# A change to a kernel

A Trainium2 kernel in raw Bass. Each change is traced through the code before it is run; then its result is given, and at the end why.

## The inputs

From the reference program:

~~~python
kernel_name = 'mk_hybrid_d2_jaxref_r8_6a40ac'
~~~

The reference program's inputs, by name, type and shape:

~~~text
L0_attn_a_x: float32 [1, 2048, 128]
L0_attn_a_W_r: float32 [128, 128]
L0_attn_a_W_k: float32 [128, 128]
L0_attn_a_W_v: float32 [128, 128]
L0_attn_a_W_w: float32 [128, 128]
L0_attn_a_W_o: float32 [128, 128]
L0_attn_a_u: float32 [16, 8]
L0_attn_a_tm_r: float32 [128]
L0_attn_a_tm_k: float32 [128]
L0_attn_a_tm_v: float32 [128]
L0_attn_a_tm_w: float32 [128]
L0_attn_a_ln_w: float32 [8]
L0_attn_a_ln_b: float32 [8]
L0_attn_b_W_qkv: float32 [384, 128]
L0_attn_b_W_out: float32 [128, 128]
L0_ffn_Wg: float32 [128, 8]
L0_ffn_bg: float32 [8]
L0_ffn_W1: float32 [8, 128, 256]
L0_ffn_b1: float32 [8, 256]
L0_ffn_W2: float32 [8, 256, 128]
L0_ffn_b2: float32 [8, 128]
L1_attn_a_W_q: float32 [128, 128]
L1_attn_a_W_k: float32 [128, 128]
L1_attn_a_W_v: float32 [128, 128]
L1_attn_a_b_q: float32 [128]
L1_attn_a_b_k: float32 [128]
L1_attn_a_b_v: float32 [128]
L1_attn_b_wq: float32 [128, 1024]
L1_attn_b_wk_down: float32 [128, 64]
L1_attn_b_wv_down: float32 [128, 64]
L1_attn_b_wk_up: float32 [32, 128]
L1_attn_b_wv_up: float32 [32, 128]
L1_attn_b_wo: float32 [1024, 128]
L1_ffn_W1: float32 [128, 512]
L1_ffn_b1: float32 [512]
L1_ffn_W2: float32 [512, 128]
L1_ffn_b2: float32 [128]
L1_ffn_ln_gamma: float32 [128]
L1_ffn_ln_beta: float32 [128]
L1_ffn_Wr: float32 [128, 8]
L1_ffn_br: float32 [8]
~~~

## The kernel

This version passes the check below. Parts that the changes do not touch are left out, as marked.

~~~python
from contextlib import ExitStack
import numpy as np
import concourse.bass as bass
from concourse import mybir
F32 = mybir.dt.float32
BF16 = mybir.dt.bfloat16
I32 = mybir.dt.int32
ALU = mybir.AluOpType
ACT = mybir.ActivationFunctionType
AX = mybir.AxisListType
RADD = bass.bass_isa.ReduceOp.add
P = 128
T = 2048
NT = T // P
CH = 512
NC = T // CH
TPC = CH // P
# ... lines 18 to 36 left out
class Chain:
    def __init__(self, eng, sem, base=0):
        self.eng, self.sem, self.base, self.n = eng, sem, base, 0
# ... lines 40 to 42 left out
    def wait(self):
        self.eng.wait_ge(self.sem, self.base + self.n)
# ... lines 45 to 47 left out
class Kernel:
# ... lines 49 to 51 left out
        sb = self.sb
# ... lines 53 to 71 left out
        self.PS = ctx.enter_context(nc.psum_tensor("PS", [P, 8, CH], F32))
    def sb(self, name, shape, dt=F32, ctx=None):
        return (ctx or self.ctx).enter_context(self.nc.sbuf_tensor("sb_" + name, shape, dt))
    def sem(self, name):
        self.n_sem += 1
        return self.ctx.enter_context(self.nc.semaphore(name))
    def bank(self, b, cols=CH):
        return self.PS[:, b, 0:cols]
N_CST = 5 + 8 + 2
class NormMemory:
    def __init__(self, k):
# ... lines 83 to 86 left out
        self.uses = 0
# ... lines 88 to 92 left out
        self.steps = k.sem("ln_steps")
class ExpertsMemory:
    def __init__(self, k):
        self.hid = [k.sem(f"hid{b}") for b in range(4)]
        self.hid_used = [k.sem(f"hid_used{b}") for b in range(4)]
        self.out = [k.sem(f"expert{b}") for b in range(2)]
        self.out_used = [k.sem(f"expert_used{b}") for b in range(2)]
        self.ready = k.sem("experts_ready")
# ... lines 101 to 114 stand in the diff
        self.read = k.sem("logits_read")
        self.shifted = k.sem("logits_shifted")
        self.exps = k.sem("router_exps")
        self.steps = k.sem("router_steps")
        self.uses = self.step_count = 0
# ... lines 120 to 123 left out
class LayerNorm(Stage):
    def __init__(self, k, src, dst, dst_t, src_ready, gamma=None, beta=None, banks=(0, 1, 2, 3)):
        self.k, self.src, self.dst, self.dst_t = k, src, dst, dst_t
        self.src_ready, self.gamma, self.beta, self.banks = src_ready, gamma, beta, banks
        self.mem = k.ln_mem
        self.use = self.mem.uses
# ... lines 130 to 132 left out
    def statistics(self, v, n, tiles):
        for i in range(tiles):
            v.bn_stats(self.mem.stats[:, bass.ds(n + i, 1), :], self.src[:, bass.ds(n + i, 1), :]) \
                .then_inc(self.mem.steps, 1)
# ... lines 137 to 141 left out
    def vector(self, v):
        m, first = self.mem, self.use * (NT + 1)
# ... lines 144 to 147 left out
        for n in range(NT):
            v.wait_ge(m.steps, first + n + 1)
            ins = v.bn_aggr(m.mv[:, n, :], m.stats[:, n, :])
        ins.then_inc(m.moments, 1)
        v.wait_ge(m.deviation, self.use + 1)
        v.reciprocal(m.rstd[:, :], m.sd[:, :]).then_inc(m.steps, 1)
        v.wait_ge(m.steps, first + NT + 1)
# ... lines 155 to 168 left out
    def scalar(self, s):
        m = self.mem
        s.wait_ge(m.moments, self.use + 1)
        s.activation(m.sd[:, :], m.mv[:, :, 1], ACT.Sqrt, bias=self.k.eps[:, :]).then_inc(m.deviation, 1)
        for c in range(NC):
            s.wait_ge(m.turned, self.chunk_ready(c))
            out = self.dst_t[:, 1 + c * CH:1 + (c + 1) * CH]
            if self.gamma is None:
                s.activation(out, self.k.bank(self.banks[c]), ACT.Copy).then_inc(m.ready, 1)
# ... lines 178 to 180 left out
class Setup(Stage):
    STEPS = 13
    def __init__(self, k):
        self.k = k
        sb = k.sb
        nc = k.nc
        self.loaded = k.sem("loaded")
# ... lines 188 to 190 left out
        self.steps = k.sem("setup_steps")
# ... lines 192 to 195 left out
        k.w0 = sb("w0", [P, 8, 256])
        k.w0b = sb("w0b", [P, 8, 2, P])
# ... lines 198 to 213 left out
        k.wkv = sb("wkv", [P, 2, 64])
        k.wc = sb("wc", [P, 8, 32])
        k.wy = sb("wy", [P, 2, P])
        self.n_zeroed = 5
    def alloc(self, ctx):
        sb = lambda n, sh, dt=F32: self.k.sb(n, sh, dt, ctx)
        self.k.wT = sb("wT", [P, 5, P])
        self.k.wvrep = sb("wvrep", [P, 8, P])
        self.rows = sb("rows", [32, P])
# ... lines 223 to 234 left out
    def loads(self):
# ... lines 236 to 253 left out
        early, out = out, []
# ... lines 255 to 276 left out
    def sync(self, sp):
        sp.dma_start(self.k.X[:, :, :], self.k.d["L0_attn_a_x"][0].rearrange("(n p) d -> p n d", p=P)) \
            .then_inc(self.loaded_x, 16)
        early, rest = self.loads()
        for dst, src in early:
            sp.dma_start(dst, src).then_inc(self.loaded, 16)
        for dst, src in rest:
            sp.dma_start(dst, src).then_inc(self.loaded_rest, 16)
# ... lines 285 to 291 left out
    def tensor(self, pe):
        k = self.k
        pe.wait_ge(self.loaded, self.n_loaded)
# ... lines 295 to 298 left out
        pe.transpose(k.PS[:, 5, P:P + 32], self.rows[:, :], k.cst[0:32, 0:32]).then_inc(self.turned[1], 1)
# ... lines 300 to 350 left out
        for ins_, _ in self.groups():
# ... lines 352 to 374 left out
        for _, out in self.groups():
# ... lines 376 to 398 left out
def split_rows(ch, v, full, rest, part, out, k):
    for r in range(3):
        src = full if r == 0 else rest
# ... lines 402 to 411 left out
        sb = k.sb
        self.steps = k.sem("perturb_steps")
# ... lines 414 to 419 left out
        self.below = sb("pbelow", [P, 2, 2, CH])
# ... lines 421 to 444 left out
        for out, src in ((self.a[:, 0, :], k.w1[:, 0, :]), (self.a[:, 1, :], w2), (self.ab[:, :], k.b1[:, 0, :]),
                         (self.ac[:, :], k.b1col[:, 0:1])):
# ... lines 447 to 478 left out
        for i, (a, src, out) in enumerate(((self.a[:, 0, :], k.w1[:, 0, :], k.w1[:, 1, :]),
                                           (self.a[:, 1, :], w2, k.w1b[:, 1, :, :].rearrange("p m d -> p (m d)")),
                                           (self.ab[:, :], k.b1[:, 0, :], k.b1[:, 1, :]),
                                           (self.ac[:, :], k.b1col[:, 0:1], k.b1col[:, 1:2]))):
# ... lines 483 to 505 left out
        self.perturb = perturb
# ... lines 507 to 511 left out
class Rwkv(Stage):
# ... lines 513 to 518 left out
        self.projected = s("projected")
# ... lines 520 to 538 left out
        self.steps = s("steps")
        self.zeroed = s("zeroed")
    def alloc(self, ctx):
        sb = lambda n, sh: self.k.sb("rw_" + n, sh, ctx=ctx)
# ... lines 543 to 679 left out
    def tensor(self, pe):
# ... lines 681 to 694 left out
        def turn(c, tail):
# ... lines 696 to 702 left out
            def values(j):
# ... lines 704 to 729 left out
class Experts(Stage):
# ... lines 731 to 745 left out
    def tensor(self, pe):
        k, E, M = self.k, self.E, self.M
        uses = E * M // 4
# ... lines 749 to 751 left out
        for sem, val in self.needs:
            pe.wait_ge(sem, val)
        pe.wait_ge(self.ln.ready, self.ln.all_ready)
        def turn(c, first):
            x = self.ht[:, bass.ds(1 + c * CH, CH)]
            def hidden(e):
                for m in range(M):
                    b, n = (e * M + m) % 4, (e * M + m) // 4
                    pe.wait_ge(self.hid_used[b], self.hid0 + c * uses + n)
                    pe.matmul(k.bank(b), self.w1(e, m), x, start=True, stop=True).then_inc(self.hid[b], 1)
            def output(e):
# ... lines 763 to 767 left out
                for m in range(M):
                    q, n = (e * M + m) % 4, (e * M + m) // 4
                    pe.wait_ge(self.hid_used[q], self.hid0 + c * uses + n + 1)
# ... lines 771 to 786 left out
    def scalar(self, s):
        k, E, M = self.k, self.E, self.M
        uses = E * M // 4
        for sem, val in self.needs:
            s.wait_ge(sem, val)
        def turn(c):
            for e in range(E):
                s.wait_ge(self.out[e % 2], self.out0 + c * (E // 2) + e // 2)
                for m in range(M):
                    b, n = (e * M + m) % 4, (e * M + m) // 4
                    s.wait_ge(self.hid[b], self.hid0 + c * uses + n + 1)
# ... lines 798 to 830 left out
class Router(Stage):
# ... lines 832 to 834 left out
        self.logits, self.shifted, self.exps, self.steps, self.read = m.logits, m.shifted, m.exps, m.steps, m.read
# ... lines 836 to 851 left out
    def vector(self, v):
# ... lines 853 to 861 left out
        v.tensor_tensor(m.p[:, :, :], m.p[:, :, :], col(m.a[:, :, :]), ALU.subtract).then_inc(self.shifted, 1)
# ... lines 863 to 871 left out
        order = k.cst[:, CST_ORDER:CST_ORDER + 8].rearrange("p (a e) -> p a e", a=1).broadcast_to(full)
# ... lines 873 to 888 left out
        assert ch.n == 22, ch.n
class CausalHeads(Stage):
    tiles_ahead = NT - TPC
# ... lines 892 to 918 stand in the diff
        m.rounded_count += NC * ns * 2
        self.stacked = [s(f"stacked{b}") for b in range(2)]
        if summed:
# ... lines 922 to 927 left out
        self.ring_free = [s(f"ring_free{b}") for b in range(self.R)]
        self.maxima = s("maxima")
        self.max_rows = [s(f"max_rows{b}") for b in range(2)]
        self.scores = [s(f"scores{p}") for p in range(2)]
        self.exps = [s(f"exps{p}") for p in range(2)]
        self.weighted = s("weighted")
# ... lines 934 to 940 stand in the diff
        self.Q = sb("Q", [P, 2, 4, self.NP, T], BF16)
# ... lines 942 to 948 stand in the diff
        self.negT = sb("negT", [3 * 4 * TPC, 2, P], BF16)
        self.O = sb("O", [P, 2, CH])
# ... lines 951 to 961 stand in the diff
                self.tab = self.k.sb(self.name + "_tab", [P, 2, T], F32, c)
    def chunk_maxima(self, g, c):
        items = []
        for i in range(TPC):
            for kc in range(c + 1):
                share = 1 if kc < c else TPC // (i + 1)
# ... lines 968 to 980 stand in the diff
            return int(min(len(items), max(late, start + steady)))
# ... lines 982 to 988 stand in the diff
            mine = steps[u] if u >= 0 else up_front
            for i in range(max(2, wanted(u + 1) - done)):
                if pending and (i > pending[0][0] or done == len(items)):
                    mine.append(("turn",) + pending.pop(0)[1])
                if done < wanted(u + 1):
                    mine.append(items[done])
                    done += 1
                    if done in turn_at:
# ... lines 997 to 1013 stand in the diff
            ring = lambda part: [(None, it) for it in part]
            if u < total:
                plan.append((u, "scores0"))
            plan += ring(mine[:a])
            if u < total:
                plan.append((u, "scores1"))
            plan += ring(mine[a:b])
            if 1 <= u <= total:
                plan.append((u - 1, "weighted"))
            plan += [(u, relay[1:]) for relay in relays if relay[0] == u]
            plan += ring(mine[b:])
        return plan
# ... lines 1026 to 1037 stand in the diff
        for c in range(NC):
            for i, (w, partner) in enumerate(self.sources):
                if c:
                    pe.wait_ge(self.rests, self.rests0 + (c - 1) * ns * (2 if self.rotate else 1) + i + 1)
# ... lines 1042 to 1046 left out
                ins.then_inc(self.projected, 1)
            if c == 0:
                pe.wait_ge(self.filled, self.use + 1)
                for n in range(NT):
# ... lines 1051 to 1053 left out
                    if n % TPC == TPC - 1:
                        ins.then_inc(self.vproj, 1)
        pe.wait_ge(self.values, (self.use + 1) * NC)
        ring = 0
        for u, item in self.plan:
# ... lines 1059 to 1064 left out
            elif u is None:
                b, uses = self.ring_bank(ring)
                pe.wait_ge(self.ring_free[b], uses)
                self.pe_item(pe, item, 5 + b).then_inc(self.ring_full[b], 1)
                ring += 1
    def pe_item(self, pe, item, bank):
# ... lines 1071 to 1078 stand in the diff
            q0 = c * CH + i * P
            for x, j in enumerate(heads):
                at = x * w
                ins = pe.matmul(k.PS[:, bank, at:at + w], self.Q[0:self.rows, g % 2, j, 0, q0:q0 + P],
                                self.K[0:self.rows, g % 2, j % self.kheads, 0, kc * CH:kc * CH + w],
# ... lines 1084 to 1088 left out
        if kind == "turn":
            _, g, c = item
# ... lines 1091 to 1094 left out
        if kind == "sum":
            _, g, c = item
# ... lines 1097 to 1106 left out
        _, g, c = item
        n = self.chunk(g, c)
        pe.wait_ge(self.normed, n + 1)
        for i in range(TPC):
            ins = pe.matmul(k.PS[:, bank, i * P:(i + 1) * P], self.On[:, n % 2, i * P:(i + 1) * P],
# ... lines 1112 to 1125 stand in the diff
        for j in (2 * p, 2 * p + 1):
            diag = kj >= c * TPC
            for m in range(self.NP):
                r = self.rows + (3 if m == 0 else 0)
                ins = pe.matmul(k.PS[:, j, q0:CH], self.K[0:r, g % 2, j % self.kheads, m, kj * P:(kj + 1) * P],
                                self.Q[0:r, g % 2, j, m, c * CH + q0:(c + 1) * CH],
# ... lines 1132 to 1135 left out
    def pe_weighted(self, pe, u):
        k = self.k
        g, c, kj, q0 = self.unit(u)
        n = self.chunk(g, c)
        last = (c + 1) * TPC - 1
        if kj == 0:
            if n > 0:
                pe.wait_ge(self.moved, n)
        for p in range(2):
# ... lines 1145 to 1182 stand in the diff
                if u >= 2:
                    s.wait_ge(self.weighted, u - 1)
                    if self.summed:
                        s.wait_ge(self.added[0], u - 1)
# ... lines 1187 to 1193 stand in the diff
                if kj == (c + 1) * TPC - 1:
                    n = self.chunk(g, c)
                    s.wait_ge(self.weighted, u)
                    if n >= 2:
                        s.wait_ge(self.normed, n - 1)
                    s.activation(self.O[:, n % 2, :], k.bank(4), ACT.Copy).then_inc(self.moved, 1)
    def write_constants(self, s, c):
        k, cols = self.k, slice(c * CH, (c + 1) * CH)
        if self.rotate:
            zeros = k.zerosb[:, :].bitcast(F32)[64:self.rows, None, None, 0:1]
            s.activation(self.Q[64:self.rows, :, :, 0, cols].bitcast(F32),
                         zeros.broadcast_to([self.rows - 64, 2, 4, CH // 2]), ACT.Copy).then_inc(self.constants, 1)
        ones = k.onesb[:, :].bitcast(F32)[:, None, None, 0:1]
        s.activation(self.K[:, :, :, 0, cols].bitcast(F32), ones.broadcast_to([P, 2, self.kheads, CH // 2]),
                     ACT.Copy).then_inc(self.constants, 1)
# ... lines 1209 to 1227 stand in the diff
            eng.tensor_tensor(acc, acc, new, ALU.add).then_inc(self.added[who], 1)
    def source_bank(self, i):
        return 2 * i if self.rotate else i
    def source(self, i):
        return self.x[:, i, :] if self.rotate else self.k.bank(self.source_bank(i))
    def vector(self, v):
        k, ch, ns = self.k, Chain(v, self.steps), len(self.sources)
# ... lines 1235 to 1237 left out
        v.memset(k.PS[:, 4, :], 0.0).then_inc(self.filled, 1)
# ... lines 1239 to 1241 left out
        for c in range(NC):
            if self.rotate:
                for i in range(ns):
                    v.wait_ge(self.projected, c * ns + i + 1)
                    cols, b = slice(c * CH, (c + 1) * CH), self.source_bank(i)
                    if c:
                        v.wait_ge(self.split, (c - 1) * ns + i + 1)
                    ch.mark(v.tensor_tensor(self.x[:, i, :], k.bank(b), self.tab[:, 0, cols], ALU.mult))
                    ch(v.tensor_tensor(self.y[:, :], k.bank(b + 1), self.tab[:, 1, cols], ALU.mult))
                    v.tensor_tensor(self.x[:, i, :], self.x[:, i, :], self.y[:, :], ALU.add).then_inc(self.rests, 1)
                    made += 1
                    v.wait_ge(self.rests, made)
            for i in range(ns):
# ... lines 1255 to 1267 stand in the diff
            if u is not None:
                if item == "weighted" and self.summed:
                    self.add_weights(v, u, 1, slice(3, 4))
                elif item[0] == "reciprocals":
                    n = self.chunk(*item[1:])
# ... lines 1273 to 1275 left out
                    v.reciprocal(self.rec[:, 0:4 * CH // P], self.sums[:, :]).then_inc(self.inverted, 1)
                continue
            b, uses = self.ring_bank(ring)
            v.wait_ge(self.ring_full[b], uses + 1)
            self.dve_item(v, ch, item, 5 + b, ring)
            ring += 1
    def turned_at(self, g, c):
        return self.ring_items().index(("turn", g, c))
    def ring_items(self):
        return [it for u, it in self.plan if u is None]
    def dve_item(self, v, ch, item, bank, ring):
        k, kind = self.k, item[0]
        b, uses = self.ring_bank(ring)
        free = self.ring_free[b]
        if kind == "max":
            _, g, c, i, kc, heads = item
# ... lines 1292 to 1296 left out
            if (i, kc, heads[-1]) == (TPC - 1, c, 3):
                neg, part = self.neg[:, n % 2, :, :], self.negp[:, n % 2, :, :, :]
                for back in range(self.R):
                    if ring >= back:
                        b, uses = self.ring_bank(ring - back)
                        v.wait_ge(self.ring_free[b], uses + 1)
                ch(v.tensor_reduce(neg, self.mp[:, n % 2, 0:c + 1, :, :].rearrange("p k j i -> p j i k"), AX.X, ALU.max,
                                   negate=True))
                if n >= 2:
                    v.wait_ge(self.max_rows[n % 2], 16 * 4 * (n // 2))
# ... lines 1307 to 1309 left out
                v.tensor_tensor(part[:, :, 2, :], neg, part[:, :, 1, :], ALU.subtract).then_inc(self.maxima, 1)
        elif kind == "turn":
            _, g, c = item
            n = self.chunk(g, c)
            if n >= 2:
                v.wait_ge(self.max_rows[n % 2], 16 * 4 * (n // 2))
            v.tensor_copy(self.negT[:, n % 2, :], k.PS[:, bank, :].bitcast(BF16)[0:3 * 4 * TPC, 0:P]).then_inc(free, 1)
        elif kind == "sum":
            _, g, c = item
            n = self.chunk(g, c)
            if self.summed:
# ... lines 1321 to 1324 left out
                v.wait_ge(free, uses + 1)
# ... lines 1326 to 1331 left out
        else:
            _, g, c = item
            xc = k.X[:, c * TPC:(c + 1) * TPC, :]
            v.tensor_tensor(xc, xc, k.bank(bank).rearrange("p (n d) -> p n d", n=TPC), ALU.add).then_inc(free, 1)
            if g == self.NQ - 1:
                v.wait_ge(free, uses + 1)
                v.sem_inc(self.ready, 1)
                if c < NC - 1 and self.next_ln:
# ... lines 1340 to 1394 stand in the diff
                if item[0] == "sums":
                    sp.wait_ge(self.moved, n + 1)
                    sp.dma_start(self.sums[:, :], rows).then_inc(self.sums_in, 16)
                else:
                    sp.wait_ge(self.inverted, n + 1)
                    sp.dma_start(rows, self.rec[:, 0:4 * CH // P]).then_inc(self.sums_out, 16)
class FullHead(Stage):
    tiles_ahead = NT - 1
    def __init__(self, k, name, ln):
        self.k, self.name, self.ln = k, name, ln
        s = lambda n: k.sem(name + "_" + n)
        self.projected = s("projected")
        self.q_ready = s("q_ready")
        self.k_ready = s("k_ready")
        self.vproj = s("vproj")
        self.values = s("values")
# ... lines 1411 to 1416 left out
        self.weighted = s("weighted")
        self.added = s("added")
        self.steps = s("steps")
        self.scale = float(P ** -0.5)
    def alloc(self, ctx):
        sb = lambda n, sh, dt=F32: self.k.sb(self.name + "_" + n, sh, dt, ctx)
# ... lines 1423 to 1429 left out
        self.sum = sb("sum", [P, 2])
        self.rec = sb("rec", [P, 2])
    def tensor(self, pe):
        k = self.k
        pe.wait_ge(self.ln.ready, self.ln.all_ready)
        def turn(c):
# ... lines 1436 to 1439 left out
            ins.then_inc(self.projected, 1)
        each(pe, NC, turn)
        for c in range(NC):
            if c >= 2:
                pe.wait_ge(self.values, c - 1)
# ... lines 1445 to 1448 left out
            ins.then_inc(self.vproj, 1)
        pe.wait_ge(self.q_ready, NC)
        pe.wait_ge(self.k_ready, NC)
        pe.wait_ge(self.values, NC)
# ... lines 1453 to 1458 left out
        def weigh(i, b):
# ... lines 1460 to 1475 left out
            ins.then_inc(self.weighted, 1)
# ... lines 1477 to 1486 left out
    def scalar(self, s):
        k = self.k
        def turn(c):
            s.wait_ge(self.projected, c + 1)
# ... lines 1491 to 1494 left out
        def tile(i, b):
            s.activation(self.qi[:, b, :], self.qT[:, bass.ds(i * P, P)], ACT.Copy).then_inc(self.tile, 1)
# ... lines 1497 to 1501 left out
        def move(i, b):
            for q in range(NC):
                s.wait_ge(self.turned, i * NC + q + 1)
                if q == 0:
                    s.wait_ge(self.weighted, i)
# ... lines 1507 to 1523 left out
    def vector(self, v):
        k = self.k
        def turn(c):
            v.wait_ge(self.projected, c + 1)
# ... lines 1528 to 1530 left out
        for c in range(NC):
            v.wait_ge(self.vproj, c + 1)
            v.tensor_tensor(self.v[:, c * TPC:(c + 1) * TPC, :],
                            k.bank(4 + c % 2).rearrange("p (n d) -> p n d", n=TPC),
                            k.bv[:, :].rearrange("p (a d) -> p a d", a=1).broadcast_to([P, TPC, P]), ALU.add) \
                .then_inc(self.values, 1)
        def maxima(i, b, first=0):
            v.wait_ge(self.scores, i + 1)
            v.tensor_reduce(self.neg[:, b:b + 1], k.PS[:, 0:NC, :].rearrange("p c n -> p (c n)"), AX.X, ALU.max,
                            negate=True).then_inc(self.steps, 1)
            v.wait_ge(self.steps, first + 2 * i)
            v.tensor_scalar(self.neg[:, b:b + 1], self.neg[:, b:b + 1], self.scale, None, ALU.mult) \
                .then_inc(self.maxima, 1)
        def add(i, b, later=True):
# ... lines 1545 to 1547 left out
            v.wait_ge(self.weighted, i + 1)
            v.reciprocal(self.rec[:, b:b + 1], self.sum[:, b:b + 1]).then_inc(self.steps, 1)
            v.wait_ge(self.steps, 2 * i + 3)
# ... lines 1551 to 1553 left out
        maxima(0, 0, first=1)
# ... lines 1555 to 1568 left out
        v.wait_ge(self.weighted, i + 1)
        v.reciprocal(self.rec[:, 1:2], self.sum[:, 1:2]).then_inc(self.steps, 1)
        v.wait_ge(self.steps, 2 * NT)
# ... lines 1572 to 1575 left out
CST_ORDER = N_CST * P
CST_COLS = N_CST * P + 8
def constants():
# ... lines 1579 to 1607 left out
def build(nc, d, upto=8, start=0):
    with ExitStack() as ctx:
        k = Kernel(nc, ctx, d)
        k.setup = Setup(k)
        perturb = Perturb(k)
# ... lines 1613 to 1630 left out
            return e.x_ready
        def rope_attention():
            ln = norm()
            blocks = ([(0, 24 * a, 0, 3) for a in range(3)],
# ... lines 1635 to 1641 stand in the diff
            return a.x_ready
        def rwkv():
            stages.append(k.setup)
# ... lines 1645 to 1662 left out
        def experts1(name, first):
# ... lines 1664 to 1677 left out
            stages.append(e)
            return e.x_ready
        def latent_attention():
            ln = norm()
            qb = [(0, 0, 0, 2), (0, 64, 0, 1), (1, 0, 0, 3)]
# ... lines 1683 to 1689 stand in the diff
            return a.x_ready
        makers = [rwkv, lambda: experts0("moe1"), rope_attention, lambda: experts0("moe2"), full_attention,
                  lambda: experts1("ffn1", True), latent_attention, lambda: experts1("ffn2", int(start) == 7)]
        for make in makers[start:int(upto)]:
            x_ready = make()
        stored = k.sem("stored")
        block = ctx.enter_context(nc.Block())
        out = d["out"][0].rearrange("(n p) d -> p n d", p=P)
        @block.sync
        def _(sp):
            for s in stages:
                s.sync(sp)
            for c in range(NC):
                for sem, val in x_ready(c):
                    sp.wait_ge(sem, val)
                sp.dma_start(out[:, c * TPC:(c + 1) * TPC, :], k.X[:, c * TPC:(c + 1) * TPC, :]) \
                    .then_inc(stored, 16)
            sp.wait_ge(stored, 16 * NC)
        @block.gpsimd
        def _(g):
# ... lines 1710 to 1712 left out
        def _(pe):
# ... lines 1714 to 1716 left out
        def _(act):
            for s in stages:
                s.scalar(act)
        @block.vector
        def _(v):
            for s in stages:
                s.vector(v)
# ... lines 1724 to 1730 stand in the diff
    nc = bacc.Bacc("TRN2", target_bir_lowering=False, num_devices=1)
    arrays = {f"in_{n}": np.ascontiguousarray(inputs[n]) for n in INPUTS}
    arrays["in_const"] = constants()
    arrays["in_rotation"] = rotation()
    d = {n[3:]: nc.dram_tensor(n, a.shape, F32, kind="ExternalInput").ap() for n, a in arrays.items()}
# ... lines 1736 to 1740 left out
~~~

## The check

Each version is built for the chip and then run in the instruction-level simulator with its race detector on. The run must end, and the outputs must be finite and agree with the reference within bounds. A version can fail by a data race, a semaphore race, a deadlock, NaN or inf, wrong values, a read of memory that it has not written, or a refusal by the build. The simulator fills memory that was never written with NaN and refuses most reads of bytes that still belong to an earlier tile.

## Change 1, to the kernel above

~~~diff
--- before.py
+++ after.py
@@ -101,14 +101,19 @@
         self.hid_count = self.out_count = self.ready_count = 0
 class CausalMemory:
     def __init__(self, k):
-        self.first = [k.sem(f"first{h}") for h in range(2)]
+        self.first = [k.sem(f"first{b}") for b in range(2)]
+        self.second = [k.sem(f"second{b}") for b in range(2)]
+        self.stored_lo = k.sem("stored_lo")
+        self.stored_hi = k.sem("stored_hi")
         self.filled = k.sem("filled")
         self.constants = k.sem("constants")
         self.vproj = k.sem("vproj")
         self.values = k.sem("values")
         self.rests = k.sem("rests")
         self.rounded = k.sem("rounded")
-        self.uses = self.first_count = self.constant_count = self.rest_count = self.rounded_count = 0
+        self.uses = self.constant_count = self.rest_count = self.rounded_count = 0
+        self.first_count = self.second_count = 0
+        self.lo_count = self.hi_count = 0
 class RouterMemory:
     def __init__(self, k):
         self.logits = k.sem("logits")
@@ -892,27 +897,34 @@
     R = 3
     AHEAD = 3
     def __init__(self, k, name, ln, quads, sources, blocks, rows, kheads, value_w, vheads, vdim, scale, wout,
-                 scratch, rotate, summed, rate):
+                 scratch, rotate, summed, rate, order, early, homes=None):
         self.k, self.name, self.ln, self.NQ = k, name, ln, quads
         self.sources, self.blocks, self.rows, self.kheads = sources, blocks, rows, kheads
         self.value_w, self.vheads, self.vdim, self.scale = value_w, vheads, vdim, scale
         self.wout, self.scratch, self.rotate, self.summed = wout, scratch, rotate, summed
         self.rate = rate
+        self.order, self.early, self.homes = order, early, homes
+        self.index = dict((gc, n) for n, gc in enumerate(order))
         self.NP = 1 + max(b[0] for b in blocks[0])
         s = lambda n: k.sem(name + "_" + n)
         if rotate:
             self.table = s("table")
         self.projected = s("projected")
         self.split = s("split")
-        self.stored = [s(f"stored{i}") for i in range(len(sources))]
         self.steps = s("steps")
         m, ns = k.causal_mem, len(sources)
-        self.first, self.filled, self.constants = m.first, m.filled, m.constants
+        self.filled, self.constants = m.filled, m.constants
+        self.first, self.second, self.stored_lo, self.stored_hi = m.first, m.second, m.stored_lo, m.stored_hi
         self.vproj, self.values, self.rests, self.rounded = m.vproj, m.values, m.rests, m.rounded
-        self.use, self.first0, self.constants0 = m.uses, m.first_count, m.constant_count
+        self.use, self.constants0 = m.uses, m.constant_count
+        self.first0, self.second0 = m.first_count, m.second_count
+        self.lo0, self.hi0 = m.lo_count, m.hi_count
+        m.first_count += 16 * self.loads_of([0]) * early // 2
+        m.second_count += 16 * self.loads_of(range(1, self.NP)) * early // 2
+        m.lo_count += 16 * NC * ns * (2 if rotate else 1)
+        m.hi_count += 16 * NC * ns
         self.rests0, self.rounded0 = m.rest_count, m.rounded_count
         m.uses += 1
-        m.first_count += 16 * self.stack_dmas
         self.n_constants = NC * (2 if rotate else 1)
         m.constant_count += self.n_constants
         m.rest_count += NC * ns * (2 if rotate else 1)
@@ -934,7 +946,10 @@
         self.moved = s("moved")
         self.normed = s("normed")
         self.ready = s("ready")
-        self.units = [(c, kj) for c in range(NC) for kj in range((c + 1) * TPC)]
+        self.starts = [0]
+        for _, c in order:
+            self.starts.append(self.starts[-1] + (c + 1) * TPC)
+        self.total = self.starts[-1]
         self.plan = self.make_plan()
     def alloc(self, ctx):
         sb = lambda n, sh, dt=F32: self.k.sb(self.name + "_" + n, sh, dt, ctx)
@@ -942,7 +957,7 @@
         self.K = sb("K", [P, 2, self.kheads, self.NP, T], BF16)
         self.vcols = self.vdim + (0 if self.summed else 1)
         self.V = sb("V", [P, NT, self.vheads, self.vcols])
-        self.acc = sb("acc", [P, 4, CH]) if self.summed else None
+        self.acc = self.homes[2] if self.summed else None
         self.mp = sb("mp", [P, 2, NC, 4, TPC])
         self.neg = sb("neg", [P, 2, 4, TPC])
         self.negp = sb("negp", [P, 2, 4, 3, TPC], BF16)
@@ -951,11 +966,15 @@
         self.On = sb("On", [P, 2, CH])
         self.rec = sb("rec", [P, CH])
         self.sums = None if self.summed else sb("sums", [P, 4 * CH // P])
+        ns = len(self.sources)
+        self.parts = sb("parts", [P, 2, ns, 3, CH], BF16)
+        if self.homes:
+            self.PT = self.homes[0:2]
+        else:
+            with ExitStack() as c:
+                pt = self.k.sb(self.name + "_PT", [P, 2, 4, CH], F32, c)
+                self.PT = [pt[:, b, :, :] for b in range(2)]
         with ExitStack() as c:
-            self.PT = self.k.sb(self.name + "_PT", [P, 2, 4, CH], F32, c)
-        with ExitStack() as c:
-            ns = len(self.sources)
-            self.parts = self.k.sb(self.name + "_parts", [P, ns, 3, CH], BF16, c)
             self.x = self.k.sb(self.name + "_x", [P, ns, CH], F32, c)
             if self.rotate:
                 self.y = self.k.sb(self.name + "_y", [P, CH], F32, c)
@@ -968,13 +987,11 @@
                 items += [("max", g, c, i, kc, tuple(range(j, j + share))) for j in range(0, 4, share)]
         return items
     def make_plan(self):
-        n = len(self.units)
-        total = self.NQ * n
+        total = self.total
         items, due = [], []
-        for g in range(self.NQ):
-            for c in range(NC):
-                items += self.chunk_maxima(g, c)
-                due.append((g * n + self.units.index((c, 0)), len(items)))
+        for n, (g, c) in enumerate(self.order):
+            items += self.chunk_maxima(g, c)
+            due.append((self.starts[n], len(items)))
         def wanted(u):
             late = max(min(d, np.ceil(d - self.rate * max(0, first - self.AHEAD - u))) for first, d in due)
             steady = (due[-1][1] - start) * u / (due[-1][0] - self.AHEAD)
@@ -982,7 +999,7 @@
         start = 0
         start = wanted(0)
         steps = [[] for _ in range(total + 7)]
-        turn_at = dict((d, (i // NC, i % NC)) for i, (u, d) in enumerate(due))
+        turn_at = dict((d, self.order[i]) for i, (u, d) in enumerate(due))
         up_front, pending = [], []
         done = 0
         for u in range(-1, total):
@@ -997,17 +1014,16 @@
                         pending.append((i + 2, turn_at[done]))
             pending = [(0, at) for _, at in pending]
         relays = []
-        for g in range(self.NQ):
-            for c in range(NC):
-                end = g * n + self.units.index((c, (c + 1) * TPC - 1))
-                if self.summed:
-                    steps[end + 2].append(("sum", g, c))
-                    steps[end + 3].append(("out", g, c))
-                else:
-                    relays.append((end + 2, "sums", g, c))
-                    relays.append((end + 4, "reciprocals", g, c))
-                    steps[end + 6].append(("sum", g, c))
-                    steps[end + 7].append(("out", g, c))
+        for n, (g, c) in enumerate(self.order):
+            end = self.starts[n + 1] - 1
+            if self.summed:
+                steps[end + 2].append(("sum", g, c))
+                steps[end + 3].append(("out", g, c))
+            else:
+                relays.append((end + 2, "sums", g, c))
+                relays.append((end + 4, "reciprocals", g, c))
+                steps[end + 6].append(("sum", g, c))
+                steps[end + 7].append(("out", g, c))
         plan = [(None, it) for it in up_front]
         for u, mine in enumerate(steps):
             a, b = (len(mine) + 3) // 4, (len(mine) + 1) // 2
@@ -1026,12 +1042,13 @@
     def ring_bank(self, ring):
         return ring % self.R, ring // self.R
     def unit(self, u):
-        g, i = divmod(u, len(self.units))
-        c, kj = self.units[i]
+        n = max(i for i in range(len(self.order)) if self.starts[i] <= u)
+        g, c = self.order[n]
+        kj = u - self.starts[n]
         q0 = max(0, kj - c * TPC) * P
         return g, c, kj, q0
     def chunk(self, g, c):
-        return g * NC + c
+        return self.index[g, c]
     def tensor(self, pe):
         k, ns = self.k, len(self.sources)
         pe.wait_ge(self.ln.ready, self.ln.all_ready)
@@ -1071,8 +1088,9 @@
         k, kind = self.k, item[0]
         if kind == "max":
             _, g, c, i, kc, heads = item
-            if g == 0:
-                pe.wait_ge(self.first[2 * c // NC], self.first0 + 16 * self.stack_dmas)
+            n = self.chunk(g, c)
+            if n < self.early:
+                pe.wait_ge(self.first[n % 2], self.first_done(n))
             else:
                 pe.wait_ge(self.stacked[g % 2], 16 * self.stack_dmas * ((g + 1) // 2))
             w = CH if kc < c else (i + 1) * P
@@ -1112,14 +1130,15 @@
                             self.wout[:, g, :], start=True, stop=True)
         return ins
     def first_unit(self, n):
-        g, c = divmod(n, NC)
-        return g * len(self.units) + self.units.index((c, 0))
+        return self.starts[n]
     def pe_scores(self, pe, u, p):
         k = self.k
         g, c, kj, q0 = self.unit(u)
         n = self.chunk(g, c)
         if p == 0 and kj == 0:
             pe.wait_ge(self.max_rows[n % 2], 16 * 4 * (n // 2 + 1))
+            if n < self.early and self.NP > 1:
+                pe.wait_ge(self.second[n % 2], self.second_done(n))
         if u == 0:
             pe.wait_ge(self.split, NC * len(self.sources))
         pe.wait_ge(self.exps[p], u)
@@ -1145,38 +1164,36 @@
             pe.wait_ge(self.exps[p], u + 1)
         for j in range(4):
             v = self.V[:, kj, (4 * g + j) if self.vheads > 4 else g, :]
-            ins = pe.matmul(k.PS[32 * j:32 * j + self.vcols, 4, q0:CH], v, self.PT[:, u % 2, j, q0:CH],
+            ins = pe.matmul(k.PS[32 * j:32 * j + self.vcols, 4, q0:CH], v, self.PT[u % 2][:, j, q0:CH],
                             start=(kj == 0), stop=(kj == last))
         ins.then_inc(self.weighted, 1)
     def scalar(self, s):
         k, v = self.k, self.vdim
         ns = len(self.sources)
         passes = 2 if self.rotate else 1
-        for c in range(NC + 1):
-            if c < NC:
-                for i in range(ns):
-                    if self.rotate:
-                        s.wait_ge(self.rests, self.rests0 + 2 * c * ns + i + 1)
-                    else:
-                        s.wait_ge(self.projected, c * ns + i + 1)
-                    if c:
-                        s.wait_ge(self.stored[i], 16 * self.split_dmas * c)
-                    s.activation(self.parts[:, i, 0, :], self.source(i), ACT.Copy).then_inc(self.rounded, 1)
-                for i in range(ns):
-                    s.wait_ge(self.rests, self.rests0 + (c + 1) * passes * ns - ns + i + 1)
-                    s.activation(self.parts[:, i, 1, :], self.x[:, i, :], ACT.Copy).then_inc(self.rounded, 1)
-                self.write_constants(s, c)
-                s.wait_ge(self.filled, self.use + 1)
-                s.wait_ge(self.vproj, self.use * NC + c + 1)
-                s.activation(self.V[:, c * TPC:(c + 1) * TPC, :, 0:v],
-                             k.PS[:, 4 + c, :].rearrange("p (n d) -> p n d", n=TPC)[:, :, 0:self.vheads * v]
-                             .rearrange("p n (h d) -> p n h d", h=self.vheads), ACT.Copy).then_inc(self.values, 1)
-            if c in (NC // 2, NC):
-                for sem in self.stored:
-                    s.wait_ge(sem, 16 * self.split_dmas * c)
-                s.wait_ge(self.constants, self.constants0 + c * self.n_constants // NC)
-                self.load_stacks(s, 0, slice((c - NC // 2) * CH, c * CH), self.first[2 * c // NC - 1])
-        total = self.NQ * len(self.units)
+        self.write_constants(s, 0)
+        for c in range(NC):
+            if c >= 2:
+                s.wait_ge(self.stored_lo, self.lo_done(c - 2))
+                s.wait_ge(self.stored_hi, self.hi_done(c - 2))
+            for i in range(ns):
+                if self.rotate:
+                    s.wait_ge(self.rests, self.rests0 + 2 * c * ns + i + 1)
+                else:
+                    s.wait_ge(self.projected, c * ns + i + 1)
+                s.activation(self.parts[:, c % 2, i, 0, :], self.source(i), ACT.Copy).then_inc(self.rounded, 1)
+            for i in range(ns):
+                s.wait_ge(self.rests, self.rests0 + (c + 1) * passes * ns - ns + i + 1)
+                s.activation(self.parts[:, c % 2, i, 1, :], self.x[:, i, :], ACT.Copy).then_inc(self.rounded, 1)
+            if c + 1 < NC:
+                self.write_constants(s, c + 1)
+            s.wait_ge(self.filled, self.use + 1)
+            s.wait_ge(self.vproj, self.use * NC + c + 1)
+            s.activation(self.V[:, c * TPC:(c + 1) * TPC, :, 0:v],
+                         k.PS[:, 4 + c, :].rearrange("p (n d) -> p n d", n=TPC)[:, :, 0:self.vheads * v]
+                         .rearrange("p n (h d) -> p n h d", h=self.vheads), ACT.Copy).then_inc(self.values, 1)
+        self.max_row_dmas(s, *self.order[0])
+        total = self.total
         for u in range(total + 1):
             if u < total:
                 _, _, _, q0 = self.unit(u)
@@ -1187,7 +1204,7 @@
                         s.wait_ge(self.added[1], u - 1)
                 for p in range(2):
                     s.wait_ge(self.scores[p], u + 1)
-                    s.activation(self.PT[:, u % 2, 2 * p:2 * p + 2, q0:CH], k.PS[:, 2 * p:2 * p + 2, q0:CH],
+                    s.activation(self.PT[u % 2][:, 2 * p:2 * p + 2, q0:CH], k.PS[:, 2 * p:2 * p + 2, q0:CH],
                                  ACT.Exp, scale=self.scale).then_inc(self.exps[p], 1)
             if u:
                 g, c, kj, _ = self.unit(u - 1)
@@ -1209,19 +1226,19 @@
     def gpsimd(self, g):
         if not self.summed:
             return
-        for u in range(self.NQ * len(self.units)):
+        for u in range(self.total):
             self.add_weights(g, u, 0, slice(0, 3))
     def add_weights(self, eng, u, who, heads):
         quad, c, kj, q0 = self.unit(u)
         n = self.chunk(quad, c)
         if kj == 0 and n:
-            b, uses = self.ring_bank(self.ring_items().index(("sum", (n - 1) // NC, (n - 1) % NC)))
+            b, uses = self.ring_bank(self.ring_items().index(("sum",) + self.order[n - 1]))
             eng.wait_ge(self.ring_full[b], uses + 1)
         if u:
             eng.wait_ge(self.added[who], u)
         for p in range(who, 2):
             eng.wait_ge(self.exps[p], u + 1)
-        new, acc = self.PT[:, u % 2, heads, q0:CH], self.acc[:, heads, q0:CH]
+        new, acc = self.PT[u % 2][:, heads, q0:CH], self.acc[:, heads, q0:CH]
         if kj == 0:
             eng.tensor_copy(acc, new).then_inc(self.added[who], 1)
         else:
@@ -1255,13 +1272,15 @@
                 v.wait_ge(self.rounded, self.rounded0 + 2 * c * ns + i + 1)
                 if c:
                     v.wait_ge(self.split, (c - 1) * ns + i + 1)
-                v.tensor_tensor(self.x[:, i, :], self.source(i), self.parts[:, i, 0, :], ALU.subtract) \
+                v.tensor_tensor(self.x[:, i, :], self.source(i), self.parts[:, c % 2, i, 0, :], ALU.subtract) \
                     .then_inc(self.rests, 1)
                 made += 1
             for i in range(ns):
                 v.wait_ge(self.rests, made - ns + i + 1)
                 v.wait_ge(self.rounded, self.rounded0 + (2 * c + 1) * ns + i + 1)
-                v.tensor_tensor(self.parts[:, i, 2, :], self.x[:, i, :], self.parts[:, i, 1, :], ALU.subtract) \
+                if c >= 2 and i == 0:
+                    v.wait_ge(self.stored_hi, self.hi_done(c - 2))
+                v.tensor_tensor(self.parts[:, c % 2, i, 2, :], self.x[:, i, :], self.parts[:, c % 2, i, 1, :], ALU.subtract) \
                     .then_inc(self.split, 1)
         ring = 0
         for u, item in self.plan:
@@ -1340,55 +1359,110 @@
                     self.next_ln.statistics(v, c * TPC, TPC)
     def x_ready(self, c):
         return [(self.ready, c + 1)]
-    split_dmas = 3
-    def load_stacks(self, sp, g, cols, done):
-        d = P // self.shape[0]
+    def parts_of(self, m, row, first, parts):
+        if self.rotate:
+            return [(m, row, first, parts)]
+        return [(m, row + 32 * p, first + p, 1) for p in range(parts)]
+    def load_stacks(self, sp, g, cols, planes, done):
+        d = P // self.heads
         for operand, heads, (src, h), blocks in ((self.Q, 4, self.q_source(g), self.blocks[0]),
                                                  (self.K, self.kheads, self.k_source(g), self.blocks[1])):
-            for m, row, first, parts in blocks:
-                sp.dma_start(operand[row:row + parts * d, g % 2, 0:heads, m, cols],
-                             self.scratch[src, h:h + heads, first * d:(first + parts) * d, cols]
-                             .rearrange("h r t -> r h t")).then_inc(done, 16)
+            for block in blocks:
+                for m, row, first, parts in self.parts_of(*block):
+                    if m not in planes:
+                        continue
+                    if self.rotate:
+                        rows = self.scratch[src, h:h + heads, first * d:(first + parts) * d, cols]
+                    else:
+                        rows = self.scratch[src, first, :, cols].rearrange("(h r) t -> h r t", r=d)[h:h + heads]
+                    sp.dma_start(operand[row:row + parts * d, g % 2, 0:heads, m, cols],
+                                 rows.rearrange("h r t -> r h t")).then_inc(done, 16)
+    def loads_of(self, planes):
+        return sum(1 for b in self.blocks[0] + self.blocks[1] for m, _, _, _ in self.parts_of(*b) if m in planes)
     def q_source(self, g):
         return (0, 4 * g) if self.rotate else (g, 0)
     def k_source(self, g):
         return (1, 4 * g) if self.rotate else (2, g)
     @property
-    def shape(self):
-        return self.scratch.shape[1], self.scratch.shape[2]
+    def heads(self):
+        return self.scratch.shape[1] if self.rotate else 4
     @property
     def stack_dmas(self):
-        return len(self.blocks[0]) + len(self.blocks[1])
+        return self.loads_of(range(self.NP))
+    def store_parts(self, sp, c):
+        ns, cols = len(self.sources), slice(c * CH, (c + 1) * CH)
+        if c:
+            sp.wait_ge(self.stored_lo, self.lo_done(c - 1))
+            sp.wait_ge(self.stored_hi, self.hi_done(c - 1))
+        for i in range(ns):
+            sp.wait_ge(self.rounded, self.rounded0 + (2 * c + 1) * ns + i + 1)
+            if self.rotate:
+                for part in range(2):
+                    sp.dma_start(self.scratch[i, :, part * 8:(part + 1) * 8, cols],
+                                 self.parts[:, c % 2, i, part, :]).then_inc(self.stored_lo, 16)
+            else:
+                sp.dma_start(self.scratch[i, 0:2, :, cols].rearrange("q p t -> p q t"),
+                             self.parts[:, c % 2, i, 0:2, :]).then_inc(self.stored_lo, 16)
+        for i in range(ns):
+            sp.wait_ge(self.split, c * ns + i + 1)
+            out = self.scratch[i, :, 16:24, cols] if self.rotate else self.scratch[i, 2, :, cols]
+            sp.dma_start(out, self.parts[:, c % 2, i, 2, :]).then_inc(self.stored_hi, 16)
+    def load_early(self, sp, n):
+        g, c = self.order[n]
+        cols = slice(c * CH, (c + 1) * CH)
+        sp.wait_ge(self.constants, self.constants0 + (c + 1) * self.n_constants // NC)
+        sp.wait_ge(self.stored_lo, self.lo_done(c))
+        if self.rotate:
+            sp.wait_ge(self.stored_hi, self.hi_done(c))
+        if n >= 2:
+            sp.wait_ge(self.first[n % 2], self.first_done(n - 2))
+        self.load_stacks(sp, g, cols, [0], self.first[n % 2])
+        if self.NP > 1:
+            sp.wait_ge(self.stored_hi, self.hi_done(c))
+            if n >= 2:
+                sp.wait_ge(self.second[n % 2], self.second_done(n - 2))
+            self.load_stacks(sp, g, cols, range(1, self.NP), self.second[n % 2])
+    def first_done(self, n):
+        return self.first0 + 16 * self.loads_of([0]) * (n // 2 + 1)
+    def second_done(self, n):
+        return self.second0 + 16 * self.loads_of(range(1, self.NP)) * (n // 2 + 1)
+    def lo_done(self, c):
+        return self.lo0 + 16 * len(self.sources) * (2 if self.rotate else 1) * (c + 1)
+    def hi_done(self, c):
+        return self.hi0 + 16 * len(self.sources) * (c + 1)
+    def max_row_dmas(self, eng, g, c):
+        n = self.chunk(g, c)
+        b, uses = self.ring_bank(self.turned_at(g, c))
+        eng.wait_ge(self.ring_free[b], uses + 1)
+        for j in range(4):
+            eng.dma_start(self.Q[self.rows:self.rows + 3, g % 2, j, 0, c * CH:(c + 1) * CH],
+                          self.negT[3 * TPC * j:3 * TPC * (j + 1), n % 2, :]).then_inc(self.max_rows[n % 2], 16)
     def sync(self, sp):
-        ns = len(self.sources)
-        heads, rows = self.shape
         sp.wait_ge(self.ln.mem.moments, self.ln.use + 1)
         if self.rotate:
             sp.dma_start(self.tab[:, :, :], self.k.d["rotation"]).then_inc(self.table, 16)
+        loaded = 0
         for c in range(NC):
-            cols = slice(c * CH, (c + 1) * CH)
-            for i, (w, partner) in enumerate(self.sources):
-                sp.wait_ge(self.split, c * ns + i + 1)
-                for part in range(3):
-                    d = rows // 3
-                    sp.dma_start(self.scratch[i, :, part * d:(part + 1) * d, cols],
-                                 self.parts[:, i, part, :]).then_inc(self.stored[i], 16)
-        for sem in self.stored:
-            sp.wait_ge(sem, 16 * self.split_dmas * NC)
-        sp.wait_ge(self.constants, self.constants0 + self.n_constants)
-        self.load_stacks(sp, 1, slice(0, T), self.stacked[1])
+            self.store_parts(sp, c)
+            if loaded < min(self.early, NC):
+                self.load_early(sp, loaded)
+                loaded += 1
+        while loaded < min(self.early, NC):
+            self.load_early(sp, loaded)
+            loaded += 1
         for u, item in self.plan:
             if item[0] == "turn":
                 _, g, c = item
-                if c == NC - 1 and 2 <= g + 1 < self.NQ:
-                    sp.wait_ge(self.weighted, g * len(self.units))
-                    self.load_stacks(sp, g + 1, slice(0, T), self.stacked[(g + 1) % 2])
                 n = self.chunk(g, c)
-                b, uses = self.ring_bank(self.turned_at(g, c))
-                sp.wait_ge(self.ring_free[b], uses + 1)
-                for j in range(4):
-                    sp.dma_start(self.Q[self.rows:self.rows + 3, g % 2, j, 0, c * CH:(c + 1) * CH],
-                                 self.negT[3 * TPC * j:3 * TPC * (j + 1), n % 2, :]).then_inc(self.max_rows[n % 2], 16)
+                if n:
+                    self.max_row_dmas(sp, g, c)
+                    if loaded < self.early:
+                        self.load_early(sp, loaded)
+                        loaded += 1
+                if c == 1 and self.early < len(self.order) and g + 1 < self.NQ:
+                    if g:
+                        sp.wait_ge(self.weighted, self.starts[self.index[g, 0]])
+                    self.load_stacks(sp, g + 1, slice(0, T), range(self.NP), self.stacked[(g + 1) % 2])
             elif item[0] in ("sums", "reciprocals"):
                 n = self.chunk(*item[1:])
                 rows = self.O[self.vdim::32, n % 2, :]
@@ -1635,7 +1709,8 @@
                       [(0, 0, 0, 3), (0, 24, 1, 2), (0, 40, 0, 1), (0, 48, 2, 1), (0, 56, 0, 2)])
             a = CausalHeads(k, "rope", ln, 4, [(k.wqkvT[:, i, :], k.wqkvT[:, 3 + i, :]) for i in range(2)],
                             blocks, 96, 4, k.wqkvT[:, 2, :], 16, 8, float(8 ** -0.5), k.woutT,
-                            d["rope_parts"], True, False, 4.0)
+                            d["rope_parts"], True, False, 4.0,
+                            [(g, c) for g in range(4) for c in range(NC)], NC)
             with ExitStack() as arena:
                 a.alloc(arena)
             stages.append(a)
@@ -1683,7 +1758,11 @@
             kb = [(0, 0, 0, 1), (0, 32, 0, 2), (1, 0, 2, 1), (1, 32, 1, 1), (1, 64, 0, 1)]
             sources = [(k.wc[:, 4 * g:4 * g + 4, :].rearrange("p h l -> p (h l)"), None) for g in range(2)]
             a = CausalHeads(k, "latent", ln, 2, sources + [(k.wkv[:, :, :].rearrange("p a l -> p (a l)"), None)], (qb, kb), 96, 1,
-                            k.wkv[:, 1, :], 2, 32, float(P ** -0.5), k.wy, d["latent_parts"], False, True, 4.5)
+                            k.wkv[:, 1, :], 2, 32, float(P ** -0.5), k.wy, d["latent_parts"], False, True, 4.5,
+                            [(g, c) for c in range(NC) for g in range(2)], 2 * NC,
+                            homes=[k.w0[:, :, :].rearrange("p (j e) h -> p j (e h)", j=4),
+                                   k.w0b[:, :, :, :].rearrange("p (j e) m d -> p j (e m d)", j=4),
+                                   perturb.below[:, :, :, :].rearrange("p w s n -> p (w s) n")])
             with ExitStack() as arena:
                 a.alloc(arena)
             stages.append(a)
@@ -1724,7 +1803,7 @@
 def scratch(nc, d):
     d["b2_scratch"] = nc.dram_tensor("b2_scratch", (2 * P,), F32).ap()
     d["rope_parts"] = nc.dram_tensor("rope_parts", (2, 16, 3 * 8, T), BF16).ap()
-    d["latent_parts"] = nc.dram_tensor("latent_parts", (3, 4, 3 * 32, T), BF16).ap()
+    d["latent_parts"] = nc.dram_tensor("latent_parts", (3, 3, P, T), BF16).ap()
 def kernel(**inputs):
     import concourse.bacc as bacc
     from concourse.bass_utils import run_bass_kernel_spmd
~~~

### Trace

1. The diff in order.
- `CausalMemory`: `second`, `stored_lo`, `stored_hi` and their counts become shared semaphores.
- `CausalHeads.__init__`: `order`, `early`, `homes`, `index`, base counts; per-source `stored` goes. `units` becomes `starts`.
- `alloc`: `acc` and `PT` may live in `homes`; `parts` gains two slots and its own space; `PT` overlays only `x`, `y`, `tab`.
- `make_plan`, `unit`, `chunk`, `first_unit`: indexed by `order`.
- PE: max items wait `first`, scores wait `second`, PT is indexed by list.
- `scalar`: constants one chunk ahead, waits at `c - 2`, stack loads gone, maxima rows of chunk 0 issued here.
- `add_weights`, `vector`: new indexing, a `stored_hi` wait.
- `load_stacks`, `store_parts`, `load_early`, `sync`: rewritten DMAs.
- Call sites: rope keeps g-major order, early 4. Latent takes c-major order, early 8, homes `w0`, `w0b`, `perturb.below`. `latent_parts` becomes (3, 3, P, T).

2. Space. Rope, bytes per partition: Q plus K 65536, V 16·16·9·4 = 9216, parts 2·2·3·512·2 = 12288, x+y+tab 4096+2048+16384 = 22528. Sum 109568, plus `sums` 64. Old latent: Q 65536, K 16384, V 4096, acc 8192, PT 16384 = 110592. New latent: 65536+16384+4096+18432+6144 = 110592. The other printed buffers have the same shapes in both stages, so the arena's former peak is not passed. Semaphores: four added, 2+3 removed.

3. Does the double slot of `parts` get overwritten early? At c=2 the scalar waits `lo_done(0)` and `hi_done(0)` before writing slot 0. The stored DMAs of c=0 have then read parts 0, 1 and 2. The `stored_hi` DMA was issued after `split`, whose vector instructions read part 1; `rests` covers the part 0 read. The vector's write of part 2 waits `hi_done(c - 2)` itself. Closed.

4. Can another increment meet a stored wait? `store_parts(c)` begins with waits for `lo_done(c - 1)` and `hi_done(c - 1)`. Latent c=0 ends at lo0+48, and c=1 is issued only after 48 has arrived, so 48 cannot mix two chunks. The Trainium skill's DMA page warns that two DMAs in flight can fill one count; here a group is always waited at its full total. Rope has 2 sources × 2 parts × 16 = 64 per chunk, and `lo_count` advances by 256, matching four chunks.

5. `first` and `second`. Latent plane 0: Q blocks expand to 2+1 loads, K to 1+2, so 6 loads, 96 per chunk. Plane 1: 3+3 = 6. With n=0,2,4,6 on parity 0, four groups make 384 = 16·6·8//2. Each group waits for n-2 before it is issued. Plane 0 uses only parts 0 and 1 on both operands, so `lo_done` suffices; plane 1 also waits `hi_done`. Rope waits both. Earlier K columns: in latent parity equals g, so its total includes them; in rope the PE met the other parity's wait with chunk n-1.

6. Shapes. `scratch[i, 0:2, :, cols]` viewed p q t is [128, 2, 512], matching `parts[:, c % 2, i, 0:2, :]`. Loading splits [128, 512] to [4, 32, 512], slices `h:h+heads`, and turns to [32, heads, 512]; destination rows are 32. With rotate, d = 128//16 = 8 as the scratch layout needs. Homes: 8·256, 8·2·128 and 2·2·512 each give [P, 4, 512] F32.

7. Do constants meet a load? Chunk c's load waits `constants0 + (c + 1) * n_constants // NC`, rope 2 per chunk, latent 1. Chunk 0's constants are now written first, but LayerNorm's scalar part precedes them and waits for `moments`, which needs all of X from the previous stage. Old arena readers that feed X are finished.

8. Is there a deadlock at rope's g+1 load, now at c == 1? Items per chunk are 11, 27, 43, 59. `start` is 56 (from 140-4·21), and steady is 56+3.574u. Turn (1,1) follows item 178, so u is about 34 or 35. The sync queue then waits `weighted` ≥ 40. Relays of (0,2) stand at u=25 and 27, already passed; those of (0,3) at 41 and 43. Turn (1,2) follows item 221, u about 46. The PE therefore reaches unit 39 without needing anything later on sync. At g=2, turn (2,1) is near u=73, waits 80; (1,2) relays are at 65, 67, (1,3) at 81, turn (2,2) near 86. Closed. Slot 0 is no longer read, since `weighted` 40 follows all scores of g=0. For g=0 the load fills unused slot 1, after all constants were awaited by `load_early(3)`.

9. Latent loads in the plan: n=4 is loaded after turn n=1, 5 after 2, 6 after 3, 7 after 4. Max items of n=4 begin after item 76, while turn 1 follows item 22. The PE has then already passed the needed turn. Waits inside `load_early` name only the constants, stores and older loads. No cycle.

10. Maxima rows: n=0 comes from the ACT queue, n=2 from SP, on one semaphore. The vector waits `max_rows[0]` ≥ 64 before filling negT for n=2, so the first group is complete. The scalar's wait on turn 0 needs only up-front ring work, which needs no exps.

11. Does the new order leave X unordered? `out(0,3)` is at step 66, `out(1,3)` at 82, with only one ring item between. The Trainium skill says a same-engine read after write needs a semaphore. Between them `add_weights` on the vector waits `added[1]` ≥ u for over ten units. Those additions were issued after `out(0,3)` on a queue the skill calls strict FIFO, and the running sum is waited every time. That wait closes it. For smaller c more ring items lie between.

12. Homes. `w0` and `w0b` are persistent; the printed names tie the second expert family to `w1`, `w1b`. The lines that show which weights `experts1` and the end of Perturb read are left out, so the last reads of `w0` and `below` are not fully provable. Nothing printed reads them after ffn1. PT and acc are read only where they were written: first units of each chunk have q0 = 0, and diagonal units read only `q0:CH`. Reuse of PT slot u%2 still waits `weighted` and `added`, since the list index is the same parity.

13. Weighing: slots, totals, ordering and plan positions all close. The riskiest new access is the Q/K load for rope's next quad, closed by `sp.wait_ge(self.weighted, self.starts[self.index[g, 0]])`, with its plan position free of a cycle. The residual doubt is hidden uses of the home buffers. The forecast is a pass.

Verdict before the run: it passes the check (chance of passing: 83 in 100).

### Result

The version passed the check. It also gave the right result on a Trainium2 chip.

## Why change 1 passed

A near version failed with a semaphore race:

~~~text
SemaphoreRace: SP (I-410) increments semaphore 117:stored_lo from 352 to 368 and is not ordered after Activation (I-11465)'s wait for it >= 352, which can be met by SP (I-383) (incremented it to 320), SP (I-385) (incremented it to 336), SP (I-387) (incremented it to 352) and also by SP (I-385) (incremented it to 336), SP (I-387) (incremented it to 352) and this update: on hardware the wait may pass after either.
~~~

From that version to this one:

~~~diff
--- before.py
+++ after.py
@@ -1392,4 +1392,7 @@
     def store_parts(self, sp, c):
         ns, cols = len(self.sources), slice(c * CH, (c + 1) * CH)
+        if c:
+            sp.wait_ge(self.stored_lo, self.lo_done(c - 1))
+            sp.wait_ge(self.stored_hi, self.hi_done(c - 1))
         for i in range(ns):
             sp.wait_ge(self.rounded, self.rounded0 + (2 * c + 1) * ns + i + 1)
~~~

The place most easily broken is the shared count `stored_lo`. Rope adds 4 × 64 = 256, so latent starts at 256, and its chunks end at 304, 352, 400 and 448.

At c = 3 Activation waits `self.lo_done(c - 2)`, which is 352, before it rewrites slot 1 of `parts`. `store_parts` opens with `sp.wait_ge(self.stored_lo, self.lo_done(c - 1))`. Chunk 2's first low store is therefore issued only when all of chunk 1's have landed, and 352 can mean only that.

The near version lacks those two waits. Its message names exactly this: I-383, I-385 and I-387 bring 320, 336 and 352 (chunk 1). I-410 brings 368 (chunk 2), and with it 352 can be reached while one chunk 1 store is still out.

In the near version rope is ordered by `load_early`, whose `g, c = self.order[n]` gives chunk c right after `store_parts(c)`. In latent's c-major order the load after `store_parts(1)` is (1, 0) and waits only for chunk 0.

The rule comes from the message. The Trainium skill's DMA page gives the ground: two DMAs in flight on one semaphore can fill a count early. The near version on a chip: not run.

The trace in hindsight. Step 4 decided it. It found the `lo_done(c - 1)` and `hi_done(c - 1)` waits and gave the right reason. Its 48 per latent chunk, 64 per rope chunk and 256 for rope recount, and with them the near message's 320 to 368 fall on chunks 1 and 2.

Step 13 called rope's next-quad load the riskiest access. Its numbers recount (wait for 40, relays at 41 and 43), but the near run broke at the stores of step 4.

Step 12 rested on left-out lines for the last reads of `w0` and `perturb.below`. The simulator pass shows no conflict there under the checker's rules, and the chip run gave the right result.

To carry over. When several chunks' DMA stores share one cumulative semaphore, check for each load order that a later chunk's increment is ordered after each wait that does not count it or after the increments that wait counts, as when the issuing queue waits for the previous chunk's full total before starting the next, because a wait elsewhere, as in `load_early`, may cover one order and not another.
